# A change to a kernel

A Trainium2 kernel in raw Bass. Each change is traced through the code before it is run; then its result is given, and at the end why.

## The inputs

The reference program's inputs, by name, type and shape:

~~~text
L0_attn_x: float32 [8, 512, 128]
L0_attn_Wq: float32 [128, 128]
L0_attn_bq: float32 [128]
L0_attn_Wk: float32 [128, 128]
L0_attn_bk: float32 [128]
L0_attn_Wv: float32 [128, 128]
L0_attn_bv: float32 [128]
L0_attn_Wp: float32 [128, 128]
L0_attn_bp: float32 [128]
L0_attn_lambda_q1: float32 [8, 1, 8]
L0_attn_lambda_k1: float32 [8, 1, 8]
L0_attn_lambda_q2: float32 [8, 1, 8]
L0_attn_lambda_k2: float32 [8, 1, 8]
L0_ffn_router_weight: float32 [8, 128]
L0_ffn_ff_pre_act_weight: float32 [8, 512, 128]
L0_ffn_gate_weight: float32 [8, 512, 128]
L0_ffn_ff_post_act_weight: float32 [8, 128, 512]
L1_attn_W_K: float32 [16, 64, 128]
L1_attn_W_Q: float32 [16, 64, 128]
L1_attn_W_V: float32 [16, 64, 128]
L1_attn_W_O: float32 [128, 1024]
L1_ffn_router_w: float32 [128, 8]
L1_ffn_router_bias: float32 []
L1_ffn_gate_w: float32 [8, 128, 64]
L1_ffn_up_w: float32 [8, 128, 64]
L1_ffn_down_w: float32 [8, 64, 128]
L1_ffn_s_gate_w: float32 [128, 256]
L1_ffn_s_up_w: float32 [128, 256]
L1_ffn_s_down_w: float32 [256, 128]
~~~

## The kernel

This version passes the check below. Parts that the changes do not touch are left out, as marked.

~~~python
from collections import Counter
import numpy as np
import concourse.bass as bass
from concourse import mybir
from concourse.alu_op_type import AluOpType as ALU
F32 = mybir.dt.float32
F32R = mybir.dt.float32r
BF16 = mybir.dt.bfloat16
I32 = mybir.dt.int32
U32 = mybir.dt.uint32
ACT = mybir.ActivationFunctionType
AX = mybir.AxisListType
NB = 8
NT = 32
E = 8
# ... lines 16 to 28 left out
        assert (n[256], n[128]) == (PAIRS[h], SINGLES)
    return passes
# ... lines 31 to 36 stand in the diff
NG = 4 * NB
# ... lines 38 to 43 stand in the diff
NU = len(UNITS)
QK_SCALE = 8 ** -0.5
# ... lines 46 to 51 left out
    def wait_ge(self, sem, value):
        if value > self.seen.get(sem.name, 0):
            self.e.wait_ge(sem, value)
            self.seen[sem.name] = value
class Signal:
    def __init__(self, nc, name, marks, step=1):
        self.sem = nc.alloc_semaphore(name)
        self.marks = list(marks)
        self.value = {m: step * (i + 1) for i, m in enumerate(self.marks)}
        self.no = {m: i for i, m in enumerate(self.marks)}
        self.step = step
        self.n = 0
    def inc(self, *mark):
        assert self.marks[self.n] == mark, (self.sem.name, self.marks[self.n], mark)
        self.n += 1
        return self.sem, self.step
    def at(self, *mark):
        return self.sem, self.value[mark]
class Chain:
    def __init__(self, nc, name):
        self.sem = nc.alloc_semaphore(name)
        self.n = 0
    def inc(self):
        self.n += 1
        return self.sem, 1
    def last(self):
        return self.sem, self.n
class Load:
    def __init__(self, nc, name):
        self.sem = nc.alloc_semaphore(name)
        self.n = 0
    def inc(self):
        self.n += 1
        return self.sem, 16
    def at(self, n):
        return self.sem, 16 * n
def schedule():
    units = []
# ... lines 90 to 97 left out
    def fill(kind, *key):
        units.append((kind, key))
    def add(kind, *key):
        units.append((kind, key))
        for k in EMPTIED.get(kind, ()):
            units.append((k, key))
# ... lines 104 to 124 left out
    def list_rows(b):
# ... lines 126 to 134 left out
        for t in range(4):
            add("scatter", b, t)
# ... lines 137 to 141 left out
            yield
    def beside(b, at):
# ... lines 144 to 150 stand in the diff
                 11: ("logits", "r", p), 14: ("q", b + 2), 15: ("k", b + 2)}
        if b == NB - 1 and at == 6:
            return [("table", 0)]
        u = units.get(at)
        return [u] if u and 0 <= u[-1] < NB and u != ("v", 1) else []
    def behind(b, at):
        Gr, p, n = 4 * b + at // 4, b - 1, b + 2
        if at % 4 == 2 and Gr + 1 < NG:
# ... lines 159 to 166 stand in the diff
            if at in (0, 2):
                add("ln2", "p", n, at // 2)
            if at in (4, 5):
                add("scale", "p", n, at - 4)
            if at == 12:
                add("bias_x", n)
        if b > 0:
# ... lines 174 to 180 left out
            if b == NB - 1:
                if at in (7, 9, 10, 13):
                    add({7: "spans", 9: "lines", 10: "rows_of", 13: "locate"}[at], 0)
                for n, (kind, when) in enumerate(((k, w) for k, w in zip(("weights", "rows") * 4,
                                                                         (11, 11, 12, 12, 13, 14, 15, 15)))):
# ... lines 186 to 203 stand in the diff
    add("v", 0)
    add("q", 1)
    for m in range(8, 16):
        add("stack", 0, m)
    add("low", "q", 1)
    add("consts")
    for n, more in enumerate(([("k", 1)], [("low", "k", 1)], [("v", 1), ("zero", 1)], [])):
# ... lines 211 to 225 stand in the diff
    filled = []
    for Gr in range(NG):
        b, g = Gr // 4, Gr % 4
        for kb in range(4):
            before = (Gr, kb - 1) if kb else (Gr - 1, 3)
            four = quarter(Gr + 2, kb) if Gr + 2 < NG else []
            for n, j in enumerate(order_of(Gr)):
# ... lines 233 to 244 left out
                if n < 2:
                    add("exp", Gr, kb, j)
                for unit in four[n:n + 1]:
                    add(*unit)
                if n >= 2:
                    add("exp", Gr, kb, j)
            for unit in beside(b, 4 * g + kb):
# ... lines 252 to 261 stand in the diff
    now = {"half": 0, "rows": 256, "chosen": False}
# ... lines 263 to 355 left out
        for part in side:
# ... lines 357 to 382 left out
    for part in side:
# ... lines 384 to 397 left out
        for late, to in ((0, b + 1), (16, b)):
# ... lines 399 to 502 left out
def program(nc, T, out):
# ... lines 504 to 508 left out
    PE, DVE, ACTE, POOL, SP = (Engine(e) for e in (nc.tensor, nc.vector, nc.scalar, nc.gpsimd, nc.sync))
    V, S, G, M, Q = nc.vector, nc.scalar, nc.gpsimd, nc.tensor, nc.sync
    def sb(name, shape, dt=F32):
        return nc.alloc_sbuf_tensor(name, shape, dt)
    def dram(name, shape, dt=F32):
        return nc.dram_tensor(name, shape, dt, kind="Internal").ap()
    def whole(t):
        return t[tuple(slice(None) for _ in t.shape)]
    ar1 = sb("ar1", [128, 16384])
# ... lines 518 to 523 left out
    ar1r, ar2r = all_r[:, 0:16384], all_r[:, 16384:24576]
# ... lines 525 to 536 left out
    lam = sb("lam", [8, 4, 8])
# ... lines 538 to 541 left out
    ln_sets = [[sb(f"ln_{n}{i}", [128, *d]) for n, d in (("st", (4, 6)), ("mv", (4, 2)), ("ve", (4,)), ("rs", (4,)),
                                                               ("nm", (4,)))]
               for i in range(2)]
    bank = [nc.alloc_psum_tensor(f"bank{i}", [128, 512], F32) for i in range(4)]
    pS = [nc.alloc_psum_tensor(f"pS{i}", [128, 1024], F32) for i in range(2)]
    misc = bank[3]
    rt0 = sb("rt0", [128, E])
    cst = sb("cst", [128, 207])
# ... lines 550 to 572 left out
    zrow = sb("zrow", [128, 512])
    wv1, wo1 = sb("wv1", [128, 1024]), sb("wo1", [128, 8, 128])
    gw1, uw1, dw1 = sb("gw1", [128, 768]), sb("uw1", [128, 768]), sb("dw1", [128, 6, 128])
    rt1, rb1 = sb("rt1", [128, E]), sb("rb1", [128, 1])
    nm1, den1, rd1 = (sb(n, [128, 8]) for n in ("nm1", "den1", "rd1"))
    xT4 = sb("xT4", [128, 4096])
# ... lines 579 to 584 stand in the diff
        return ar1r[64 * a + 32:64 * a + 64, 8192 * i:8192 * i + 8192].bitcast(F32)
    vst = [ar2[:, 2048 * i:2048 * i + 2048].rearrange("p (k h c) -> p k h c", k=4, h=16) for i in range(2)]
# ... lines 587 to 594 left out
    dq = [dram(f"dq{i}", [16, 18, 512]) for i in range(2)]
    dk = [dram(f"dk{i}", [16, 24, 512]) for i in range(2)]
    dm = [dram(f"dm{i}", [32, 128]) for i in range(2)]
    bST = [bank[0][:, :], bank[1][:, :], pS[0][:, 0:512]]
    bS, bO = [pS[0][:, 512:1024], pS[1][:, 0:512], pS[1][:, 512:1024]], bank[2]
    wx_at = [ar1[:, 5632:7168], ar2[:, 0:1536], xT4[:, 0:1536], xT4[:, 2304:3840]]
    wx = [t.rearrange("p (m f) -> p m f", m=3) for t in wx_at]
    xe, xe_r = ([a[:, 256 * i:256 * i + 256].rearrange("p (t d) -> p t d", d=128) for i in range(NWS)]
                for a in (ar1, ar1r))
# ... lines 604 to 610 stand in the diff
    po = [bank[0], bank[1]]
    gat = [[ar2[:, 6656 + 256 * i + 128 * n:6784 + 256 * i + 128 * n] for n in range(2)] for i in range(NGR)]
    wqk = [res[:, :], oT[:, :]] + [att[i][:, :, :].rearrange("p t d -> p (t d)") for i in range(2)]
    zT = ar2[:, 0:4096].rearrange("p (r n) -> p r n", r=8)
    v1 = [ar1[:, 4096 * i:4096 * i + 4096].rearrange("p (k f) -> p k f", k=4) for i in range(2)]
    yT = [[ar1[:, 8192 + 1024 * i + 512 * a:8704 + 1024 * i + 512 * a] for a in range(2)] for i in range(2)]
    pr_, pr_r = ([a[:, 10240 + 512 * i:10752 + 512 * i] for i in range(7)] + [c[:, 7680:8192]]
                 for a, c in ((ar1, ar2), (ar1r, ar2r)))
# ... lines 619 to 627 left out
    xin = T["x"].rearrange("(t p) d -> p t d", p=128)
    oview = out.rearrange("(t p) d -> p t d", p=128)
    def B4(b):
        return slice(4 * b, 4 * b + 4)
# ... lines 632 to 639 left out
    c_pe, c_dve, c_act, c_pool = (Chain(nc, n) for n in ("own_pe", "own_dve", "own_act", "own_pool"))
# ... lines 641 to 654 left out
        elif kind in BY_ACT or kind in BY_DVE:
# ... lines 656 to 661 left out
    def misc_free(*use):
# ... lines 663 to 665 left out
        if use[0] == "place" and was[0] == "shift":
            was = misc_before[was]
        return (s_mact if was in s_mact.value else s_mdve).at(*was)
    s_id = Signal(nc, "consts", [(n,) for n in ("zero_id", "ones", "half", "identf", "zrow", "mask0",
# ... lines 670 to 678 stand in the diff
    s_norm = Signal(nc, "normed", of("apply"))
    s_norm_a = Signal(nc, "normed_by_act", [k[:2] for k in of("scale") if k[2] == 1])
    s_xb = Signal(nc, "x_plus_bias", of("bias_x"))
# ... lines 682 to 710 left out
    s_eo = Signal(nc, "rows_ready", of("outward"))
# ... lines 712 to 733 left out
    s_aw = Signal(nc, "gate_weighed", [k for k in of("gate") if k[1] < 4])
    s_down = Signal(nc, "down", [k for k in of("down") if k[0] % 2 == 0])
# ... lines 736 to 744 stand in the diff
    a_out = [Load(nc, f"a_out{b}") for b in range(NB)]
    a_gd = [Load(nc, f"a_gd{b}") for b in range(NB)]
    a_gw = [Load(nc, f"a_gw{i}") for i in range(2)]
# ... lines 748 to 753 left out
    def weights_col(p):
        h, w, n = PASSES[p]
        return n if w == 256 else PAIRS[h] + n
    def rows_col(p):
        h, w, n = PASSES[p]
        return 2 * n if w == 256 else 2 * PAIRS[h] + n
    def rows_in_of(p):
# ... lines 761 to 767 stand in the diff
        return s_pv.at(4 * b + 3, 3, 3)
    def normed(stage, b):
        return (s_norm_a if (stage, b) in s_norm_a.value else s_norm).at(stage, b)
    XN = {"p": "turn", "c": "turn1"}
    xn_users = [(XN[k[1]], k[2]) for k in of("apply", "scale") if k[1] in XN and (k[0] == "apply" or k[3] == 0)]
# ... lines 773 to 777 left out
    def keys_done(b, r):
        return (s_key_taken if keys_apart(b, r, 1) else s_mdve).at(*((b, r, 1) if keys_apart(b, r, 1)
# ... lines 780 to 785 stand in the diff
        if stage == "r":
# ... lines 787 to 790 left out
    def sync_program():
        def load(sem, dst, src):
            Q.dma_start(dst, src).then_inc(*sem.inc())
        def begin():
            load(a_x[0], x[:, 0:4, :], xin[:, 0:4, :])
            for dst, src in ((w0, "W0"), (bqk, "bqk"), (bvp, "bvp"), (lam, "lam")):
# ... lines 797 to 816 stand in the diff
            elif a == 1:
                SP.wait_ge(*s_full.at("fin", NG - 1))
            else:
                SP.wait_ge(*s_full.at("at", NB - 4 + a))
            load(a_wqk, wqk[a], T["wqk1"][a])
# ... lines 822 to 828 stand in the diff
            Q.dma_start(dq[i][:, 8:16, :], qkp[0][:, 1, :]).then_inc(*a_dq[i].inc())
        def k_rows(b):
            i = b % 2
# ... lines 832 to 838 stand in the diff
            SP.wait_ge(*low_done("k", b))
            Q.dma_start(dk[i][:, 8:16, :], qkp[1][:, 1, :]).then_inc(*a_dk[i].inc())
        def shift(Gr):
            i = Gr % 2
            SP.wait_ge(*s_mact.at("shift", Gr))
            if Gr >= 2:
                SP.wait_ge(*a_ms[i].at(2 * (Gr // 2)))
            Q.dma_start(dm[i], mT[i]).then_inc(*a_dm[i].inc())
        def clear(b, half):
            SP.wait_ge(*s_id.at("zrow"))
            h = list_of(b)
            at = 512 * (b - EARLY * h)
            rows = rows_in[h].rearrange("(e n) d -> e n d", e=E)[4 * half:4 * half + 4, at:at + 512, :]
# ... lines 852 to 858 stand in the diff
                        eo[i][:, 0:w].rearrange("p (t d) -> p t d", d=128)).then_inc(*a_eo[i].inc())
        def gates_out(b):
            SP.wait_ge(*s_mact.at("gturn", b))
            Q.dma_start(gd[b].rearrange("e (t n) -> t e n", t=4), gT[b % 2][:, :]).then_inc(*a_gd[b].inc())
        def gates_in(b):
            i = b % 2
            SP.wait_ge(*a_gd[b].at(1))
            if b < 2:
                SP.wait_ge(*s_v.at(8 * (NB - 1) - 1, 3))
            else:
                SP.wait_ge(*s_aw.at(b - 2, 3))
            experts = gd[b].rearrange("(c a) n -> a c n", a=2)
            for a in range(2):
                Q.dma_start(gw[i][64 * a:64 * a + 64, :, :],
                            experts[a][None, :, :].broadcast_to([64, 4, 512])).then_inc(*a_gw[i].inc())
        def down(t):
            if t % 4 == 3:
                b = t // 4
                SP.wait_ge(*s_y.at(t - 1))
# ... lines 878 to 884 stand in the diff
            if kind in mine:
                mine[kind](*key)
        for b in range(NB):
            SP.wait_ge(*a_out[b].at(1))
    def tensor_program():
        def turned(src, use):
            PE.wait_ge(*misc_free(*use))
            PE.wait_ge(*s_id.at("identf"))
# ... lines 893 to 895 left out
        def turn(b):
            PE.wait_ge(*normed("p", b))
            turned(xn_r, ("turn", b))
        def q_rows(b):
            PE.wait_ge(*s_mact.at("turn", b))
# ... lines 901 to 903 left out
        def k_rows(b):
# ... lines 905 to 909 left out
        def v_rows(b):
# ... lines 911 to 916 left out
        def lam_():
            PE.wait_ge(*s_nlv.at("dve"))
            PE.wait_ge(*s_id.at("ones"))
            PE.wait_ge(*misc_free("lam"))
            M.matmul(misc[:, 0:1], onesf[0:8, :], lamw[:, 23:24], start=True, stop=True).then_inc(*s_full.inc("lam"))
# ... lines 922 to 928 stand in the diff
            M.matmul(bS[n % 3], qst[b % 2][rows, i, 128 * qb:128 * qb + 128], kst[b % 2][rows, i, :], start=True,
                     stop=True).then_inc(*s_sc.inc(Gr, c))
        def shift(Gr):
            i = Gr % 2
            PE.wait_ge(*s_mp.at(Gr))
            PE.wait_ge(*misc_free("shift", Gr))
            PE.wait_ge(*s_id.at("identf"))
            M.transpose(misc[0:32, 0:128].bitcast(F32R), mp[i][:, :, :].rearrange("p q c -> p (q c)").bitcast(F32R),
                        identr[:, :]).then_inc(*s_full.inc("shift", Gr))
        def exp_(Gr, kb, j):
            b, i, a = Gr // 4, 2 * (Gr % 4) + j // 2, j % 2
            n, rows = s_st.no[Gr, kb, j], slice(64 * a, 64 * a + 64)
            PE.wait_ge(*a_ones[b % 2].at(2))
            PE.wait_ge(*a_ms[Gr % 2].at(2 * (Gr // 2 + 1)))
# ... lines 943 to 946 left out
            M.matmul(bST[n % 3], kst[b % 2][rows, i, 128 * kb:128 * kb + 128], qst[b % 2][rows, i, :], start=True,
                     stop=True).then_inc(*s_st.inc(Gr, kb, j))
        def pv(Gr, kb, j):
# ... lines 950 to 953 left out
            PE.wait_ge(*s_ex.at(Gr, kb, j))
# ... lines 955 to 959 left out
        def at(b):
            PE.wait_ge(*s_diff.at(b))
            turned(att_r[b % 2], ("at", b))
# ... lines 963 to 985 left out
        def place(b):
            h = list_of(b)
            ahead = rsum[:, 4 * b + h:4 * b + h + 4, :]
# ... lines 989 to 1068 left out
        def heads(b, r, a):
# ... lines 1070 to 1172 left out
        mine = {"turn": turn, "q": q_rows, "k": k_rows, "v": v_rows, "lam": lam_, "scores": scores, "shift": shift,
# ... lines 1174 to 1183 left out
    def scalar_program():
        def turn(b):
# ... lines 1186 to 1189 left out
        def q_rows(b):
# ... lines 1191 to 1195 left out
        def k_rows(b):
            if b == 0:
# ... lines 1198 to 1201 left out
                for a in (0, 2):
                    S.dma_start(dk[0][:, 8 * a:8 * a + 8, :], qkp[1][:, 0, :]).then_inc(*a_dk[0].inc())
                ACTE.wait_ge(*low_done("k", 0))
                S.dma_start(dk[0][:, 8:16, :], qkp[1][:, 1, :]).then_inc(*a_dk[0].inc())
                return
            ACTE.wait_ge(*s_full.at("k", b))
            ACTE.wait_ge(*a_dk[(b - 1) % 2].at(3 * ((b - 1) // 2 + 1)))
            S.activation(qkp[1][:, 0, :].bitcast(F32R), misc[:, :], ACT.Identity,
                         bias=bqk[:, 1:2]).then_inc(*s_hi.inc("k", b))
        def scale(stage, b, half):
            rstd, nm = ln_sets[LN_SET[stage]][3:5]
            ACTE.wait_ge(*s_rstd.at(stage, b))
# ... lines 1214 to 1220 left out
            for t in (2 * half, 2 * half + 1):
                ins = S.activation(dst[:, t, :], x[:, 4 * b + t, :], ACT.Identity, bias=nm[:, t:t + 1],
                                   scale=rstd[:, t:t + 1])
            if half:
                ins.then_inc(*s_norm_a.inc(stage, b))
        def lam_():
# ... lines 1227 to 1236 stand in the diff
                S.dma_start(rows_out[h][ROWS[h]:ROWS[h] + 1, :], zrow[0:1, 0:128]).then_inc(*a_zr.inc())
        def shift(Gr):
            i = Gr % 2
            ACTE.wait_ge(*s_full.at("shift", Gr))
            if Gr >= 2:
                ACTE.wait_ge(*a_dm[i].at(Gr // 2))
            S.copy(mT[i], misc[0:32, 0:128]).then_inc(*s_mact.inc("shift", Gr))
        def exp_(Gr, kb, j):
            n = s_st.no[Gr, kb, j]
            ACTE.wait_ge(*s_st.at(Gr, kb, j))
            S.activation(pt[n % NPT], bST[n % 3], ACT.Exp, scale=QK_SCALE).then_inc(*s_ex.inc(Gr, kb, j))
        def take(Gr):
# ... lines 1249 to 1251 left out
            S.copy(oT[:, :], bO[:, :]).then_inc(*s_oT.inc(Gr))
        def at(b):
            ACTE.wait_ge(*s_full.at("at", b))
            if b:
                ACTE.wait_ge(*s_full.at("op", b - 1))
            S.copy(aT[:, :], misc[:, :]).then_inc(*s_mact.inc("at", b))
        def rturn(b):
# ... lines 1259 to 1261 left out
            S.copy(xsT[:, :], misc[:, :]).then_inc(*s_mact.inc("rturn", b))
        def logits(stage, b):
            ACTE.wait_ge(*s_mdve.at("logits", stage, b))
            S.activation(rd[:, B4(b), :], rd[:, B4(b), :], ACT.Exp).then_inc(*s_lexp.inc(stage, b))
        def place(b):
            ACTE.wait_ge(*s_full.at("place", b))
            S.copy(flat(rpos, b), misc[:, 128:160]).then_inc(*s_mact.inc("place", b))
        def xturn(p):
# ... lines 1270 to 1273 left out
            S.copy(xeT[p % 2][:, 0:w], row_bank[:, 0:w]).then_inc(*s_xeT.inc(p))
        def hidden(p, f):
            w = PASSES[p][1]
            ACTE.wait_ge(*s_hid.at(p, f))
            S.activation(sg[f][:, 0:w], pg[f][:, 256:256 + w], ACT.Silu).then_inc(*s_silu.inc(p, f))
# ... lines 1279 to 1287 stand in the diff
                ACTE.wait_ge(*s_full.at("v1", b - 2, 3, 1) if b > 2 else s_b2.at(0, 3, 1))
# ... lines 1289 to 1291 left out
            S.copy(xnT[b % 2][:, :], misc[:, :]).then_inc(*s_mact.inc("turn1", b))
        def v1_(b, t, n):
# ... lines 1294 to 1296 left out
            if b >= 2:
# ... lines 1298 to 1305 stand in the diff
            else:
                ACTE.wait_ge(*s_full.at("v1", b, t, n))
                S.copy(o, misc[:, :]).then_inc(*s_mact.inc("v1", b, t, n))
        def heads(b, r, a):
# ... lines 1310 to 1314 left out
            S.copy(yT[n % 2][1], bank[2][:, :]).then_inc(*s_key_taken.inc(b, r, 1))
# ... lines 1316 to 1350 left out
        mine = {"turn_": turn, "q": q_rows, "k": k_rows, "scale": scale, "lam": lam_, "zero": zero, "consts": consts,
# ... lines 1352 to 1358 left out
    def vector_program():
        def after():
            DVE.wait_ge(*c_dve.last())
        ln_before = {}
        for sets in ("pc", "rd"):
            those = [k for k in lns if k[0] in sets]
# ... lines 1365 to 1382 left out
        def ln(stage, b):
            ln_tiles(stage, b, range(4))
        def ln2(stage, b, half):
            ln_tiles(stage, b, range(2 * half, 2 * half + 2))
        def apply(stage, b):
# ... lines 1388 to 1406 left out
        def ones_of_v():
# ... lines 1408 to 1417 left out
        def low(what, b):
            low_part(what, b, bank[0] if (what, b) == ("k", 0) else misc)
        def v_rows(b):
# ... lines 1421 to 1425 left out
            V.tensor_tensor(vst[i][:, :, :, 0:8], misc[:, :].rearrange("p (t h d) -> p t h d", t=4, h=16),
                            bvp[:, 0, :].rearrange("p (h d) -> p h d", d=8)[:, None, :, :]
                            .broadcast_to([128, 4, 16, 8]), ALU.add).then_inc(*s_mdve.inc("v", b))
        def lam_():
# ... lines 1430 to 1440 left out
            V.tensor_scalar(lamw[:, 23:24], lamw[:, 22:23], 0.8, -1.0 / 8, ALU.add,
# ... lines 1442 to 1450 stand in the diff
            V.memset(segm[:, 0:256:NT], 0.0)
# ... lines 1452 to 1472 left out
        def diff(b):
            i = b % 2
            DVE.wait_ge(*s_mdve.at("fin", 4 * b + 3))
            DVE.wait_ge(*s_mdve.at("lam"))
# ... lines 1477 to 1506 left out
        def chosen(stage, b):
# ... lines 1508 to 1517 left out
        def place(b):
# ... lines 1519 to 1535 left out
        def table(h):
            n_all, pieces, pairs, made, left = counts_of(h)
# ... lines 1538 to 1558 left out
        def spans(h):
            n_all, pieces, pairs, made, left = counts_of(h)
# ... lines 1561 to 1745 left out
        def v1_(b, t, n):
            if n:
                return
            DVE.wait_ge(*s_full.at("v1", b, t, 0))
            if b >= 2:
# ... lines 1751 to 1758 stand in the diff
                return
            n = 8 * b + r
            DVE.wait_ge(*s_full.at("heads", b, r, a))
            if n >= 2:
                DVE.wait_ge(*s_s1.at(4 * (n - 2) + 3, 1))
            V.tensor_copy(yT[n % 2][a], misc[:, :]).then_inc(*s_mdve.inc("heads", b, r, a))
        def soft(u):
            w = 128 * (UNITS[u][2] + 1)
            DVE.wait_ge(*s_id.at("mask"))
# ... lines 1768 to 1809 left out
        def down(t):
            DVE.wait_ge(*down_full(t))
# ... lines 1812 to 1818 stand in the diff
                "hit": hit_, "over": over_, "more": more, "tied": tied, "keep": keep, "back": back, "share": share, "combine": combine,
                "v1": v1_, "heads": heads, "soft": soft, "norm": norm, "turnp": turnp, "op1": op1,
                "weigh1": weigh1, "gate": gate, "down": down}
        for kind, key in order:
            if kind in mine:
                mine[kind](*key)
    def pool_program():
        def after():
            POOL.wait_ge(*c_pool.last())
        def begin():
            G.memset(identf[:, :], 0.0).then_inc(*s_id.inc("zero_id"))
            G.memset(onesf[:, :], 1.0).then_inc(*s_id.inc("ones"))
            G.memset(mhalf[:, :], -0.5).then_inc(*s_id.inc("half"))
            POOL.wait_ge(*s_id.at("zero_id"))
# ... lines 1833 to 1853 stand in the diff
            G.affine_select(out=maskf[:, 384:512], in_=maskf[:, 384:512], compare_op=ALU.is_ge, fill=NEG, base=0,
                            pattern=[[-1, 128]], channel_multiplier=1).then_inc(*s_id.inc("mask"))
            G.affine_select(out=ustrict[:, :], in_=onesf[:, :], compare_op=ALU.is_gt, fill=0.0, base=0,
                            pattern=[[1, 128]], channel_multiplier=-1).then_inc(*s_id.inc("ustrict"))
            G.memset(warm[:, :], 0.0).then_inc(*s_id.inc("warm"))
            POOL.wait_ge(*s_id.at("warm"))
            G.memset(zero_rows(1, 1), 0.0).then_inc(*s_zp.inc(1))
            POOL.wait_ge(*s_zp.at(1))
        def ln(stage, b):
# ... lines 1863 to 1868 stand in the diff
            ins = G.tensor_tensor(rstd[:, :], ve[:, :], mhalf[:, 0:4], ALU.pow)
            ins.then_inc(*(c_pool.inc() if by_act else s_rstd.inc(stage, b)))
            if by_act:
                after()
                G.tensor_tensor(ve[:, :], mv[:, :, 0], rstd[:, :], ALU.mult).then_inc(*c_pool.inc())
                after()
                G.tensor_scalar(nm[:, :], ve[:, :], -1.0, None, ALU.mult).then_inc(*s_rstd.inc(stage, b))
        def ln2(stage, b, half):
            if half:
                ln(stage, b)
        def bias_x(b):
            POOL.wait_ge(*normed("p", b))
            POOL.wait_ge(*a_w0.at(4))
            G.tensor_tensor(x[:, B4(b), :], x[:, B4(b), :], bvp[:, 1, :][:, None, :].broadcast_to([128, 4, 128]),
# ... lines 1883 to 1898 stand in the diff
                dst, src, rows, of_ = qst[i], dq[i], 18 if n else 16, 0
            else:
                POOL.wait_ge(*a_dk[i].at(3 * (b // 2 + 1)))
                dst, src, rows, of_ = kst[i], dk[i], 16, 8 * n
            heads = src.bitcast(F32R).rearrange("(i a) c n -> a c i n", a=2)
            G.dma_start(dst[64 * a + 16 * n:64 * a + 16 * n + rows, pairs, :],
                        heads[a][of_:of_ + rows, pairs, :]).then_inc(*sem.inc())
        def parts(Gr):
# ... lines 1907 to 1909 left out
            if Gr >= 2:
                POOL.wait_ge(*s_full.at("shift", Gr - 2))
            G.tensor_copy(mp[i][:, :, 0:4].bitcast(F32R), mv_).then_inc(*c_pool.inc())
# ... lines 1913 to 1915 left out
        def land(Gr):
            b, g, i = Gr // 4, Gr % 4, Gr % 2
            POOL.wait_ge(*a_dm[i].at(Gr // 2 + 1))
            if b >= 2:
                POOL.wait_ge(*st_done(b - 2))
            heads = dm[i].bitcast(F32R).rearrange("(q c i a) n -> a c i q n", q=4, c=2, a=2)
            for a in range(2):
                G.dma_start(qst[b % 2][64 * a + 32:64 * a + 34, 2 * g:2 * g + 2, :]
                            .rearrange("c i (q n) -> c i q n", q=4), heads[a]).then_inc(*a_ms[i].inc())
        def chosen(stage, b):
# ... lines 1926 to 1934 left out
        def ahead(b):
# ... lines 1936 to 1944 left out
        def place(b):
# ... lines 1946 to 1960 left out
        def scatter(b, t):
# ... lines 1962 to 1983 left out
        def weights(p):
# ... lines 1985 to 1988 left out
            else:
                POOL.wait_ge(*pv_done(NB - 2))
                POOL.wait_ge(*st_done(NB - 2))
                POOL.wait_ge(*a_dq[1].at(2 * (NB // 2)))
                POOL.wait_ge(*a_dk[1].at(3 * (NB // 2)))
# ... lines 1994 to 1996 left out
        def fetch(b, t, n):
# ... lines 1998 to 2000 left out
            else:
# ... lines 2002 to 2013 stand in the diff
                                          axis=0)).then_inc(*a_ga[t].inc())
        def norm(u):
            w, c = 128 * (UNITS[u][2] + 1), 2 * (u % 4)
            POOL.wait_ge(*s_r1.at(u))
            for a in range(2):
                p = pr_[(2 * u + a) % NP][:, 0:w]
                G.tensor_scalar(p, p, rd1[:, c + a:c + a + 1], 1.0, ALU.mult, ALU.mult).then_inc(*s_p1.inc(u, a))
        def gate(b, c):
# ... lines 2022 to 2024 left out
            POOL.wait_ge(*s_gm.at(b, c))
# ... lines 2026 to 2032 stand in the diff
        for kind, key in order:
            if kind in mine:
                mine[kind](*key)
# ... lines 2036 to 2075 left out
def kernel(**inputs):
# ... lines 2077 to 2080 left out
    T = {n: nc.dram_tensor("in_" + n, a.shape, mybir.dt.from_np(a.dtype), kind="ExternalInput").ap()
# ... lines 2082 to 2086 left out
~~~

## The check

Each version is built for the chip and then run in the instruction-level simulator with its race detector on. The run must end, and the outputs must be finite and agree with the reference within bounds. A version can fail by a data race, a semaphore race, a deadlock, NaN or inf, wrong values, a read of memory that it has not written, or a refusal by the build. The simulator fills memory that was never written with NaN and refuses most reads of bytes that still belong to an earlier tile. The race detector takes semaphore waits and drains, with what follows from them, as order. Queue order serves between TensorE's matmuls and transposes, except in the row-tile case below; on another engine it does not order a compute instruction's write after an earlier compute instruction's read, whatever the distance. It also counts as data races, when nothing orders them, two engines on one PSUM bank and 32-partition quadrant, reads included; two matmuls from different row tiles of one tiling mode into one bank and quadrant; and two Pool instructions in which different Q7 cores both read or both write the same 16 partitions, the cores being counted from each operand's start partition. A wait on an engine's compute instruction covers its earlier compute instructions. Most reads of SBUF or PSUM bytes last written under another tensor's name are refused, padding included.

## Change 1, to the kernel above

~~~diff
--- before.py
+++ after.py
@@ -31,6 +31,7 @@
 PASSES = pass_order()
 FIRST = sum(h == 0 for h, w, n in PASSES)
 NP_ = len(PASSES)
+LATE = 14
 EPS = 1.1920929e-07
 LN_EPS = 1e-5
 NEG = -1e10
@@ -38,6 +39,7 @@
 AR1_AT = 16512
 NPT = 8
 NWS = 4
+NEO = 4
 NGR = 4
 NP = 8
 UNITS = [(b, r, qb) for b in range(NB) for r in range(8) for qb in (3, 0, 2, 1)]
@@ -144,7 +146,7 @@
         Gr, p = 4 * b + at // 4, b - 1
         if at % 4 == 0:
             units = [("shift", Gr + 1)] if Gr + 1 < NG else []
-            return units + ([("place", b - 2)] if at == 0 and b > 1 else [])
+            return units + ([("place", b - 2)] if at == 4 and b > 1 else [])
         if at % 4 == 1:
             return [("fin", Gr - 1)] if Gr else []
         units = {2: ("at", p), 3: ("op", p), 6: ("v", b + 1), 7: ("turn", b + 2), 10: ("rturn", p),
@@ -159,8 +161,11 @@
             add("land", Gr + 1)
         if at % 4 == 3 and Gr + 2 < NG:
             add("parts", Gr + 2)
+        if at == 15 and b > 0:
+            fill("choose", "r", p)
+            add("ahead", p)
         if b + 1 < NB:
-            for m, when in enumerate((0, 1, 2, 2, 3, 3, 4, 5)):
+            for m, when in enumerate((0, 0, 2, 2, 2, 2, 2, 2)):
                 if when == at:
                     add("stack", b + 1, m)
         if n < NB:
@@ -186,18 +191,18 @@
                     if at == when:
                         add(kind, n // 2)
             if at == 14:
-                add("chosen", "r", p)
-                add("ahead", p)
+                fill("chosen", "r", p)
         if b > 1:
-            if at == 2:
+            if at == 6:
                 add("rows_at", p - 1)
-            if at in (4, 6, 8, 10):
-                add("scatter", p - 1, at // 2 - 2)
+            for t, when in enumerate((7, 8, 9, 10) if b == NB - 1 else (8, 10, 12, 14)):
+                if at == when:
+                    add("scatter", p - 1, t)
         if at in (9, 13):
             add("clear", b, at // 4 - 2)
     add("zero", 0)
-    for unit in (("ln", "p", 0), ("ones_of_v",), ("apply", "p", 0), ("ln", "p", 1), ("turn", 0), ("apply", "p", 1),
-                 ("q", 0), ("low", "q", 0), ("k", 0), ("low", "k", 0), ("turn", 1)):
+    for unit in (("ones_of_v",), ("ln", "p", 0), ("zero_more",), ("apply", "p", 0), ("ln", "p", 1), ("turn", 0),
+                 ("apply", "p", 1), ("q", 0), ("low", "q", 0), ("k", 0), ("low", "k", 0), ("lam",), ("turn", 1)):
         add(*unit)
     for m in range(8):
         add("stack", 0, m)
@@ -211,15 +216,15 @@
         for unit in quarter(0, n) + more:
             add(*unit)
     add("parts", 0)
-    add("shift", 0)
-    add("land", 0)
-    for b in range(2):
-        add("bias_x", b)
-    add("ones", 1)
     for n in range(4):
         for unit in quarter(1, n):
             add(*unit)
-    add("lam")
+        if n == 0:
+            add("shift", 0)
+            add("land", 0)
+            for b in range(2):
+                add("bias_x", b)
+            add("ones", 1)
     add("parts", 1)
     def order_of(Gr):
         return JS if Gr + 2 < NG else (0, 1, 2, 3)
@@ -252,10 +257,8 @@
                 fill(*unit)
                 filled += emptied(*unit)
             behind(b, 4 * g + kb)
-            if Gr == 0 and kb == 1:
-                add("late", 0)
-            if Gr == 2 and kb == 1:
-                add("late", 1)
+            if kb in (2, 3) and g and 2 * (3 * b + g - 1) + kb - 2 < LATE:
+                add("late", 2 * (3 * b + g - 1) + kb - 2)
     for j in order_of(NG - 1):
         add("pv", NG - 1, 3, j)
     add("take", NG - 1)
@@ -579,6 +582,7 @@
     rows_in = [dram(f"rows_in{h}", [E * LIST[h], 128]) for h in range(2)]
     rows_out = [dram(f"rows_out{h}", [ROWS[h] + 1, 128]) for h in range(2)]
     ab = ar1r[:, :].rearrange("p (r s i n) -> p r s i n", r=2, s=2, i=8)
+    kst_f = ar1[:, :].rearrange("p (r s i n) -> p r s i n", r=2, s=2, i=8)[:, 0, 1]
     qst = [ab[:, i, 0] for i in range(2)]
     kst = [ab[:, i, 1] for i in range(2)]
     def zero_rows(i, a):
@@ -604,7 +608,7 @@
     xeT = [ar1[:, 1024 + 256 * i:1280 + 256 * i] for i in range(2)]
     hT = [[ar1[:, 2048 + 1024 * i + 256 * f:2304 + 1024 * i + 256 * f] for f in range(4)] for i in range(2)]
     sg = [ar1[:, 4096 + 256 * i:4352 + 256 * i] for i in range(4)]
-    eo = [ar1[:, 5120 + 256 * i:5376 + 256 * i] for i in range(2)]
+    eo = [ar1[:, n:n + 256] for n in (5120, 5376, 1536, 1792)]
     wx_rows = T["wx"].rearrange("e p m f -> (e p) (m f)")
     row_bank = bank[2]
     pg = [pS[i // 2][:, 512 * (i % 2):512 * (i % 2) + 512] for i in range(4)]
@@ -670,9 +674,8 @@
                                                 "mask", "ustrict", "warm")])
     s_v1s = Signal(nc, "ones_of_v", [(0,), (1,)])
     s_seg = Signal(nc, "segments", [("seg",)])
-    s_zd = Signal(nc, "zero_rows_by_dve", [(0,)])
     s_zp = Signal(nc, "zero_rows_by_pool", [(0,), (1,)])
-    s_za = Signal(nc, "zero_rows_by_act", [(0,)])
+    s_za = Signal(nc, "zero_rows_by_act", [(0,), (1,)])
     lns = [k[1:3] for k in of("ln", "ln2") if k[0] == "ln" or k[3] == 1]
     s_var = Signal(nc, "variance", lns)
     s_rstd = Signal(nc, "rstd", lns)
@@ -736,9 +739,10 @@
     s_y = Signal(nc, "down_added", s_down.marks)
     a_x = [Load(nc, f"a_x{b}") for b in range(NB)]
     a_w0, a_rt, a_cst, a_w1, a_wqk, a_zr = (Load(nc, f"a_{n}") for n in ("w0", "rt", "cst", "w1", "wqk", "zr"))
-    a_zq, a_st0 = Load(nc, "a_zq"), Load(nc, "a_st_first")
-    a_dq, a_dk, a_dm, a_st, a_ones, a_ms, a_eo = (
-        [Load(nc, f"a_{n}{i}") for i in range(2)] for n in ("dq", "dk", "dm", "st", "ones", "ms", "eo"))
+    a_zq, a_st0, a_k0 = Load(nc, "a_zq"), Load(nc, "a_st_first"), Load(nc, "a_k_first")
+    a_dq, a_dk, a_dm, a_st, a_ones, a_ms = (
+        [Load(nc, f"a_{n}{i}") for i in range(2)] for n in ("dq", "dk", "dm", "st", "ones", "ms"))
+    a_eo = [Load(nc, f"a_eo{i}") for i in range(NEO)]
     a_zero = [Load(nc, f"a_zero{b}") for b in range(NB)]
     a_sc = [Load(nc, f"a_sc{i}") for i in range(3)]
     a_wx, a_xe, a_ga = ([Load(nc, f"a_{n}{i}") for i in range(NWS)] for n in ("wx", "xe", "ga"))
@@ -761,7 +765,12 @@
         return a_xe[p % NWS].at(sum(PASSES[q][1] // 128 for q in range(p % NWS, p + 1, NWS)))
     def stacked(Gr):
         b = Gr // 4
-        return a_st0.at(8) if Gr == 0 else a_st[b % 2].at(8 * (b // 2 + 1))
+        if b == 0:
+            return [a_st0.at(4), a_k0.at(4)] if Gr == 0 else [a_st[0].at(4), a_k0.at(8)]
+        return [a_st[b % 2].at(8 * (b // 2 + 1) - (0 if b % 2 else 4))]
+    def wait_all(engine, those):
+        for one in those:
+            engine.wait_ge(*one)
     def st_done(b):
         return s_st.at(4 * b + 3, 3, 3)
     def pv_done(b):
@@ -780,6 +789,8 @@
                                                                      else ("heads", b, r, 1)))
     def down_full(t):
         return s_full.at("down", t) if t % 2 else s_down.at(t)
+    def stored(n):
+        return [a_eo[i].at((n - i + NEO - 1) // NEO) for i in range(NEO)]
     def hidden_last(p):
         return s_hid.at(p, 3)
     def x_done(b, stage):
@@ -797,20 +808,32 @@
                 load(a_w0, whole(dst), T[src])
             for i in range(2):
                 load(a_zq, dq[i][:, 16:18, :], T["zeros"].rearrange("h (c n) -> h c n", c=2))
-            load(a_x[1], x[:, 4:8, :], xin[:, 4:8, :])
+            for b in (1, 2):
+                load(a_x[b], x[:, B4(b), :], xin[:, B4(b), :])
         def late(n):
-            if n == 0:
-                SP.wait_ge(*stacked(0))
-                SP.wait_ge(*stacked(1))
-                load(a_x[2], x[:, B4(2), :], xin[:, B4(2), :])
+            if n in (0, 3, 4, 5, 6):
+                b = 3 if n == 0 else n + 1
+                load(a_x[b], x[:, B4(b), :], xin[:, B4(b), :])
+            elif n == 1:
+                load(a_rt, rt0[:, :], T["rt0"])
+            elif n == 2:
+                load(a_cst, cst[:, :], T["cst"])
+            else:
+                t_, name = ((wv1, "wv1"), (wo1, "wo1"), (gw1, "gw1"), (uw1, "uw1"), (dw1, "dw1"), (rt1, "rt1"),
+                            (rb1, "rb1"))[n - 7]
+                load(a_w1, whole(t_), T[name])
+        def stack(b, m):
+            if b > 0 or m % 8 < 4:
                 return
-            for b in range(3, NB):
-                load(a_x[b], x[:, B4(b), :], xin[:, B4(b), :])
-            load(a_rt, rt0[:, :], T["rt0"])
-            load(a_cst, cst[:, :], T["cst"])
-            for t_, n in ((wv1, "wv1"), (wo1, "wo1"), (gw1, "gw1"), (uw1, "uw1"), (dw1, "dw1"), (rt1, "rt1"),
-                          (rb1, "rb1")):
-                load(a_w1, whole(t_), T[n])
+            part, m = m // 8, m % 8
+            a, n = m // 2 % 2, m % 2
+            pairs = slice(2, 8) if part else slice(0, 2)
+            SP.wait_ge(*s_za.at(0))
+            SP.wait_ge(*s_zp.at(0))
+            SP.wait_ge(*a_dk[0].at(3))
+            heads = dk[0].rearrange("(i a) c n -> a c i n", a=2)
+            Q.dma_start(kst_f[64 * a + 16 * n:64 * a + 16 * n + 16, pairs, :],
+                        heads[a][8 * n:8 * n + 16, pairs, :]).then_inc(*a_k0.inc())
         def qk_weights(a):
             if a == 0:
                 SP.wait_ge(*low_done("k", NB - 1))
@@ -822,7 +845,7 @@
         def q_rows(b):
             i = b % 2
             if b >= 2:
-                SP.wait_ge(*stacked(4 * b - 5))
+                wait_all(SP, stacked(4 * b - 5))
             SP.wait_ge(*s_hi.at("q", b))
             Q.dma_start(dq[i][:, 0:8, :], qkp[0][:, 0, :]).then_inc(*a_dq[i].inc())
             SP.wait_ge(*low_done("q", b))
@@ -832,7 +855,7 @@
             if b == 0:
                 return
             if b >= 2:
-                SP.wait_ge(*stacked(4 * b - 5))
+                wait_all(SP, stacked(4 * b - 5))
             SP.wait_ge(*s_hi.at("k", b))
             for a in (0, 2):
                 Q.dma_start(dk[i][:, 8 * a:8 * a + 8, :], qkp[1][:, 0, :]).then_inc(*a_dk[i].inc())
@@ -852,7 +875,7 @@
             Q.dma_start(rows.rearrange("e (p r) d -> p e (r d)", p=128),
                         zrow[:, None, :].broadcast_to([128, 4, 512])).then_inc(*a_zero[b].inc())
         def outward(p):
-            i, (h, w, n) = p % 2, PASSES[p]
+            i, (h, w, n) = p % NEO, PASSES[p]
             at = 128 * rows_col(p)
             SP.wait_ge(*s_eo.at(p))
             Q.dma_start(rows_out[h][at:at + w, :].rearrange("(t p) d -> p t d", p=128),
@@ -878,7 +901,7 @@
                 SP.wait_ge(*s_mdve.at("down", t))
                 Q.dma_start(oview[:, B4(b), :], x[:, B4(b), :]).then_inc(*a_out[b].inc())
         begin()
-        mine = {"late": late, "q": q_rows, "k": k_rows, "shift_": shift, "clear": clear,
+        mine = {"late": late, "stack": stack, "q": q_rows, "k": k_rows, "shift_": shift, "clear": clear,
                 "outward": outward, "wqk": qk_weights, "gturn": gates_out,
                 "gates_in": gates_in, "down": down}
         for kind, key in order:
@@ -922,7 +945,7 @@
         def scores(Gr, c):
             b, i, qb, a = Gr // 4, 2 * (Gr % 4) + c // 8, c % 8 // 2, c % 2
             n, rows = s_sc.no[Gr, c], slice(64 * a, 64 * a + 64)
-            PE.wait_ge(*stacked(Gr))
+            wait_all(PE, stacked(Gr))
             PE.wait_ge(*a_ones[b % 2].at(2))
             if n >= 3:
                 PE.wait_ge(*s_mx.at(*s_mx.marks[n - 3]))
@@ -1227,10 +1250,9 @@
             ACTE.wait_ge(*c_dve_lam)
             S.activation(lamw[:, 20:22], lamw[:, 18:20], ACT.Exp).then_inc(*s_lam.inc("act"))
         def zero(i):
-            if i:
-                ACTE.wait_ge(*s_id.at("zrow"))
-                S.copy(ar1r[32:64, 8192:16384].rearrange("p (m n) -> p m n", n=512),
-                       zrow[32:64, None, :].broadcast_to([32, 16, 512])).then_inc(*s_za.inc(0))
+            ACTE.wait_ge(*s_id.at("zrow"))
+            S.copy(ar1r[32:64, 8192 * i:8192 * i + 8192].rearrange("p (m n) -> p m n", n=512),
+                   zrow[32:64, None, :].broadcast_to([32, 16, 512])).then_inc(*s_za.inc(i))
         def consts():
             ACTE.wait_ge(*s_id.at("zrow"))
             for h in range(2):
@@ -1279,9 +1301,9 @@
         def outward(p):
             i, w = p % 2, PASSES[p][1]
             ACTE.wait_ge(*s_out.at(p))
-            if p >= 2:
-                ACTE.wait_ge(*a_eo[i].at(p // 2))
-            S.copy(eo[i][:, 0:w], po[i][:, 0:w]).then_inc(*s_eo.inc(p))
+            if p >= NEO:
+                ACTE.wait_ge(*a_eo[p % NEO].at(p // NEO))
+            S.copy(eo[p % NEO][:, 0:w], po[i][:, 0:w]).then_inc(*s_eo.inc(p))
         def turn1(b):
             ACTE.wait_ge(*s_full.at("turn1", b))
             if b >= 2:
@@ -1298,8 +1320,8 @@
                 ACTE.wait_ge(*s_v.at(8 * (b - 1) - 1, 3))
             else:
                 ACTE.wait_ge(*s_out.at(NP_ - 1))
-                ACTE.wait_ge(*a_eo[0].at((NP_ + 1) // 2))
-                ACTE.wait_ge(*a_eo[1].at(NP_ // 2))
+                for done in stored(NP_):
+                    ACTE.wait_ge(*done)
             if b == 0:
                 ACTE.wait_ge(*s_b2.at(0, t, 1))
                 S.copy(o, bank[2][:, :]).then_inc(*s_b2_taken.inc(0, t, 1))
@@ -1442,9 +1464,6 @@
                             ALU.mult).then_inc(*s_nlv.inc("dve"))
             DVE.wait_ge(*s_full.at("lam"))
             V.tensor_copy(nlv[:, :], misc[:, 0:1]).then_inc(*s_mdve.inc("lam"))
-        def zero(i):
-            if i == 0:
-                V.memset(zero_rows(0, 0), 0.0).then_inc(*s_zd.inc(0))
         def consts():
             V.memset(segm[:, :], 1.0).then_inc(*c_dve.inc())
             after()
@@ -1751,8 +1770,8 @@
                 DVE.wait_ge(*s_v.at(8 * (b - 1) - 1, 3))
             else:
                 DVE.wait_ge(*s_out.at(NP_ - 1))
-                DVE.wait_ge(*a_eo[0].at((NP_ + 1) // 2))
-                DVE.wait_ge(*a_eo[1].at(NP_ // 2))
+                for done in stored(NP_):
+                    DVE.wait_ge(*done)
             V.tensor_copy(v1[b % 2][:, t, 0:512], misc[:, :]).then_inc(*s_mdve.inc("v1", b, t, 0))
         def heads(b, r, a):
             if keys_apart(b, r, a):
@@ -1812,7 +1831,7 @@
             V.tensor_tensor(x[:, t, :], bank[2 + t % 2][:, 0:128], x[:, t, :],
                             ALU.add).then_inc(*(s_mdve.inc("down", t) if t % 2 else s_y.inc(t)))
         mine = {"ln": ln, "ln2": ln2, "apply": apply, "ones_of_v": ones_of_v, "low": low,
-                "v_": v_rows, "lam": lam_, "zero": zero, "consts": consts,
+                "v_": v_rows, "lam": lam_, "consts": consts,
                 "scores": scores, "fin_": fin, "diff": diff, "op_": op, "logits_": logits, "likely": likely,
                 "bias": bias, "top": top, "chosen": chosen, "place_": place, "rows_at": rows_at, "table_": table,
                 "spans": spans, "lines": lines, "rows_of": rows_of, "locate": locate, "hidden": hidden, "weigh": weigh, "try": try_, "count": count,
@@ -1833,21 +1852,21 @@
             G.affine_select(out=identr[:, :], in_=identr[:, :], compare_op=ALU.not_equal, fill=1.0, base=0,
                             pattern=[[-1, 128]], channel_multiplier=1).then_inc(*s_id.inc("identf"))
         def ones(i):
-            if i:
-                POOL.wait_ge(*s_za.at(0))
-                POOL.wait_ge(*s_zp.at(1))
-            else:
-                POOL.wait_ge(*s_zd.at(0))
-                POOL.wait_ge(*s_zp.at(0))
+            POOL.wait_ge(*s_za.at(i))
+            POOL.wait_ge(*s_zp.at(i))
             for a in range(2):
                 G.dma_start(kst[i][64 * a + 32:64 * a + 34, :, :],
                             T["ones"].bitcast(F32R).rearrange("p (i n) -> p i n", i=8)).then_inc(*a_ones[i].inc())
         def zero(i):
             if i == 0:
                 POOL.wait_ge(*s_id.at("identf"))
-                G.memset(zero_rows(0, 1), 0.0).then_inc(*s_zp.inc(0))
-                ones(0)
                 G.memset(zrow[:, :], 0.0).then_inc(*s_id.inc("zrow"))
+                POOL.wait_ge(*s_id.at("zrow"))
+                G.memset(zero_rows(0, 1)[:, 0:4096], 0.0).then_inc(*c_pool.inc())
+        def zero_more():
+            POOL.wait_ge(*s_rstd.at("p", 0))
+            G.memset(zero_rows(0, 1)[:, 4096:8192], 0.0).then_inc(*s_zp.inc(0))
+            ones(0)
         def consts():
             G.memset(maskf[:, :], 0.0).then_inc(*s_id.inc("mask0"))
             POOL.wait_ge(*s_id.at("mask0"))
@@ -1863,6 +1882,8 @@
             mv, ve, rstd, nm = ln_sets[LN_SET[stage]][1:5]
             POOL.wait_ge(*s_var.at(stage, b))
             POOL.wait_ge(*s_id.at("half"))
+            if (stage, b) == ("p", 0):
+                after()
             G.tensor_scalar(ve[:, :], mv[:, :, 1], LN_EPS, None, ALU.add).then_inc(*c_pool.inc())
             after()
             by_act = (stage, b) in s_norm_a.value
@@ -1883,16 +1904,15 @@
                             ALU.add).then_inc(*s_xb.inc(b))
         def stack(b, m):
             i, part, m = b % 2, m // 8, m % 8
+            if b == 0 and m >= 4:
+                return
             a, n = m // 2 % 2, m % 2
             sem, pairs = (a_st0, slice(0, 2)) if b == 0 and part == 0 else (a_st[i], slice(0 if b else 2, 8))
             if b >= 2:
                 POOL.wait_ge(*st_done(b - 2))
-            elif b == 1:
-                POOL.wait_ge(*s_za.at(0))
-                POOL.wait_ge(*s_zp.at(1))
-            else:
-                POOL.wait_ge(*s_zd.at(0))
-                POOL.wait_ge(*s_zp.at(0))
+            else:
+                POOL.wait_ge(*s_za.at(b))
+                POOL.wait_ge(*s_zp.at(b))
             if m < 4:
                 POOL.wait_ge(*a_dq[i].at(2 * (b // 2 + 1)))
                 POOL.wait_ge(*a_zq.at(2))
@@ -2002,12 +2022,8 @@
                 POOL.wait_ge(*pv_done(NB - 1))
             POOL.wait_ge(*a_zr.at(2))
             POOL.wait_ge(*s_idx.at("idx"))
-            if h:
-                POOL.wait_ge(*a_eo[0].at((NP_ + 1) // 2))
-                POOL.wait_ge(*a_eo[1].at(NP_ // 2))
-            else:
-                POOL.wait_ge(*a_eo[0].at((FIRST + 1) // 2))
-                POOL.wait_ge(*a_eo[1].at(FIRST // 2))
+            for done in stored(NP_ if h else FIRST):
+                POOL.wait_ge(*done)
             G.indirect_dma_start(
                 gat[t][n], None, rows_out[h],
                 bass.IndirectOffsetOnAxis(ap=idx[n][:, 4 * b + t:4 * b + t + 1],
@@ -2026,7 +2042,7 @@
             G.tensor_tensor(aa[b % 2][:, c, :], aa[b % 2][:, c, :], gw[b % 2][:, c, :],
                             ALU.mult).then_inc(*s_aw.inc(b, c))
         begin()
-        mine = {"ln_": ln, "ln2": ln2, "bias_x": bias_x, "zero": zero, "consts": consts, "ones": ones, "stack": stack, "parts": parts,
+        mine = {"ln_": ln, "ln2": ln2, "bias_x": bias_x, "zero": zero, "zero_more": zero_more, "consts": consts, "ones": ones, "stack": stack, "parts": parts,
                 "land": land, "choose": chosen, "ahead": ahead,
                 "pick": place, "number": rows_at, "scatter": scatter, "rows": rows, "weights": weights,
                 "fetch": fetch, "norm": norm, "gate": gate}
~~~

### Trace

1. Hunks in order.
   - Constants `LATE`, `NEO`.
   - Slots move: `place` 0→4, `rows_at` 2→6, `scatter` to 8/10/12/14 (7..10 in the last block), `chosen`/`choose`/`ahead` split, `stack` of the next block to slots 0 and 2.
   - Prologue: `zero_more` added, `lam`, `shift 0`, `land 0` and `ones 1` moved; `late` cut into 14 pieces.
   - New F32 view `kst_f`; `eo` grows to four slots.
   - Semaphores: `s_zd` dropped, `s_za` gets (0,),(1,), new `a_k0`, four `a_eo`.
   - `stacked` returns a list; `stored(n)` is new. SP gets a `stack`; the Pool `stack` returns for b = 0, m >= 4.
   - ACT zeroes both buffers; the DVE `zero` is removed; the Pool memset is split.

2. `eo` slots: columns 5120, 5376, 1536, 1792, each 256 wide. Neighbours are `xeT` 1024..1535, `hT` from 2048, `sg` 4096..5119 and `wx_at[0]` from 5632. No overlap. The ACT writer waits `a_eo[p % NEO].at(p // NEO)`: p=4 waits slot 0 for 1, p=5 slot 1 for 1, p=9 slot 1 for 2. Exactly the previous stores of that slot are counted, so reuse is ordered.

3. `stored(n)` gives `(n - i + 3) // 4` for slot i. With n=5: 2, 1, 1, 1, sum 5. With n=8: 2 each. It counts every store of each slot, so the gather and `v1_` waits cover all of them.

4. `late` pieces: n = 2*(3b+g-1)+kb-2 for g=1..3, kb=2,3. b=0 gives 0..5, b=1 gives 6..11, b=2 gives 12 and 13 at g=1. x blocks 3,4,5,6,7 load at n=0,3,4,5,6, and block 2 moves to `begin`. Block 3 is first normalised in b=1 (`n = b + 2`) and is issued in Gr 1; block 7 is normalised in b=5 and issued in b=1. Names 7..13 index seven weights. Each x block has its own semaphore. This closes.

5. Zeroing. Pool: `zrow`, a wait on it, then columns 0..4095 of `zero_rows(0, 1)` on `c_pool`; `zero_more` waits its own `s_rstd` of ("p", 0), writes 4096..8191 and increments `s_zp` (0). Could a reader of the first half be early? A wait on `s_zp.at(0)` covers earlier Pool instructions, and in `ln` ("p", 0) `after()` waits the first memset too. ACT `zero(0)` writes partitions 32..63 after `zrow` and posts `s_za.inc(0)`; `ones(0)` waits both. `zrow` is still the fifth mark of `s_id`, after `identf`. `s_zp` order is 0, then 1 in `consts`. Rows are written before the ones DMA lands on them.

6. Operands of the SP stack. The source is plain `dk[0]` F32 and the destination `kst_f` F32, so no cast occurs; the Trainium skill's DMA page says an HWDGE queue cannot cast and a float32r destination always casts, which explains the view. `kst_f` is r=0, s=1, the same columns as `kst[0]`. m%8=4: a=0, n=0, partitions 0..15, `dk` rows 0..15; m%8=7: a=1, n=1, partitions 80..95, rows 8..23 of 24. Legal. How the alias of `ar1` and `all_r` is declared stands in lines left out; `xe, xe_r` and `pr_, pr_r` already use paired views.

7. Counts of the split. Pool for b=0: m=0..3 on `a_st0` (4), m=8..11 on `a_st[0]` (4). Block 2 adds 8, giving 12 = 8*2-4. `a_st[1]`: block 1 gives 8, block 3 gives 16. Those targets match. `a_k0`: SP m=4..7 gives 4 DMAs, m=12..15 gives 4 more, so 8 in all, 128 counts. `stacked(1)` waits 128, which is full. `stacked(0)` waits `a_k0.at(4)` = 64.

8. Question: can the second four `a_k0` DMAs be in flight when PE waits for 64? Schedule: `stack 0` m=0..7, then `v 0`, `q 1`, `stack 0` m=8..15, then `low q 1`, and `scores` of Gr 0 in the later `quarter(0, n)`. SP issues m=4..7 after `a_dk[0].at(3)`. Then SP `q_rows(1)`: b=1 takes no `stacked` wait; it waits `s_hi.at("q", 1)` and `low_done("q", 1)`. Then m=12..15: `s_za` 0, `s_zp` 0 and `a_dk[0]` 3 are already in `seen`, so no wait is emitted.

9. Do `s_hi` or `low_done` for q 1 imply that the first four DMAs landed? They depend on the projection matmul of block 1, the ACT activation and the DVE low part, working from `xnT`, `misc` and `qkp[0]`. The printed waits in this path do not name `a_k0`; its only printed waits come through `stacked`, used by PE `scores` and by SP `q_rows`/`k_rows` with b >= 2. No PE score need run before SP issues m=12..15. Eight DMAs can therefore be outstanding on one semaphore.

10. Effect: 64 can be made of, for example, 48 counts from three first-part DMAs, 10 from the fourth and 6 from engines already finished on m=12. PE would then read `kst[0]` rows of pairs 0..1 before they land. The Trainium skill's DMA page warns about exactly this: two DMAs in flight on one semaphore can fill each other's count, and completion is not FIFO per issuing engine. Being on one SP queue does not help. The Pool half avoids it, since its parts use `a_st0` and `a_st[0]`. The wait at 64 can be met by different increments.

11. Later slots. `place` at 4 still follows `shift` in the same list, so the `misc_before` exception sees the same pair. `ahead(b-2)` is issued at slot 15 of block b-1, ahead of `place(b-2)`; `rows_at` at 6 follows, `scatter` from 8, and in the last block 7..10 ends before `rows` at 11. What guards the scatter's source stands in lines left out.

12. `stack(b+1)` at slots 0 and 2 waits `st_done(b-1)`, all issued in the previous block, and `dq`/`dk` DMAs whose `q`/`k` were filled at slots 14/15 of block b-1. Scores of block b+1 begin at Gr 4b+2, slot 8. No cycle is visible.

13. Weighing: the buffer splits, zero rows and `stored` counts close. The fault is `a_k0`, one semaphore for two groups of four SP loads with a partial wait at 64 in `stacked(0)`. It lies in the prologue, at the first scores, ahead of anything else questionable. The forecast is a semaphore race, reported before any wrong value; the remaining doubt is whether the detector regards loads of one queue as ordered.

Verdict before the run: it fails with a semaphore race (chance of passing: 17 in 100).

### Result

The version read memory that it had not written, or went out of bounds.

~~~text
RuntimeError: Attempt to read data for sbuf tensor all_r_49 (id: 14) accessed memory that's potentially conflicting with
  - ar1 (line 515, 
~~~

## Trying a fix

The message refuses a read of `all_r_49` (id 14) because its bytes conflict with `ar1`, declared at line 515; the rest is cut. The added `kst_f` is a view of `ar1`, and the SP `stack` fills rows 0..31 and 64..95 of block 0's keys through it. PE `scores` reads those bytes through `kst[0]`, a view of `all_r`. Step 6 passed this pairing. The DMA needs an F32 destination to avoid a cast on SP, but under the name `all_r`: bitcasting `ar1r`, as `zero_rows` does, supplies both and keeps the loads on SP. Steps 8 to 10 also hold: m = 12..15 can raise `a_k0` while PE waits for 64, so SP must first wait for the four earlier loads. No other new view has the name fault.

~~~diff
--- before.py
+++ after.py
@@ -583,5 +583,5 @@
     rows_out = [dram(f"rows_out{h}", [ROWS[h] + 1, 128]) for h in range(2)]
     ab = ar1r[:, :].rearrange("p (r s i n) -> p r s i n", r=2, s=2, i=8)
-    kst_f = ar1[:, :].rearrange("p (r s i n) -> p r s i n", r=2, s=2, i=8)[:, 0, 1]
+    kst_f = ar1r[:, :].bitcast(F32).rearrange("p (r s i n) -> p r s i n", r=2, s=2, i=8)[:, 0, 1]
     qst = [ab[:, i, 0] for i in range(2)]
     kst = [ab[:, i, 1] for i in range(2)]
@@ -832,4 +832,6 @@
             SP.wait_ge(*s_zp.at(0))
             SP.wait_ge(*a_dk[0].at(3))
+            if part:
+                SP.wait_ge(*a_k0.at(4))
             heads = dk[0].rearrange("(i a) c n -> a c i n", a=2)
             Q.dma_start(kst_f[64 * a + 16 * n:64 * a + 16 * n + 16, pairs, :],
~~~

Writer and reader now share the name `all_r`, while source and destination of the SP loads stay F32. The wait for 64 orders the second four increments after the four that PE counts, with no new semaphore and no cycle, since those loads need no PE score. The main risks are a build rule on F32 writes feeding a float32r matmul, although `zero_rows` already makes such writes, and a fault further on in the moved schedule. Chance of passing: 70 in 100.

The patched version passed the check.

The run confirms that the two edits together satisfy the check, not that each is needed; nothing ran on a chip. The bitcast changes no address or bit, so there it only quiets the check. The declaration that makes `ar1` and `all_r` share bytes stands in lines left out; the message names the two as conflicting. The wait closes the count hazard, unproven alone. "SP must first wait" is too strong: a semaphore of its own for m = 12..15 would also do. The patch gives up the overlap of the two groups on SP; the change otherwise stays.

## Why change 1 failed

The check decides the naming fault: for most reads, the matmul's of `kst[0]` included, bytes must be read under the name that last wrote them. Before the change Pool wrote `kst[i]` itself from `src.bitcast(F32R)`, so the K stack had one name. The mixed names would likely harm no chip, since both address the same bytes and a plain F32 copy moves them unchanged.

For the count, an increment is safe if ordered after the wait or after the counted increments; before the change, `a_st0` and `a_st[0]` kept the groups apart.

The trace in hindsight. Step 6 went wrong. It saw the same columns under two names, tested the cast and the partitions, and let the rest go with "`xe, xe_r` and `pr_, pr_r` already use paired views". It never asked under which name the bytes are last written before the read. The printed definitions of `kst_f`, `ab` and `kst`, with the check's last sentence, settle that. That other paired views exist does not show that this mixed write and read is accepted.

Steps 8 to 10 hold: all eight loads may be in flight, and 48 + 10 + 6 makes 64. That is a real hazard on a chip, but the first run stopped elsewhere, and the patched version closes it together with the name, so no run shows how the detector judges it. Step 13 ranked it first because step 6 had closed.

To carry over. When a change adds a second view of a buffer, for a DMA's dtype or for any other reason, name the tensor behind each read of those bytes and the tensor behind the last write before it; under this check they must be the same for most reads, this matmul's included, even where the addresses and bits agree.
